# A change to a kernel

A Trainium2 kernel in raw Bass. Each change is traced through the code before it is run; then its result is given, and at the end why.

## The inputs

From the reference program:

~~~python
kernel_name = 'mk_macaron_d2_jaxref_r8_a1f1e8'
~~~

The reference program's inputs, by name, type and shape:

~~~text
L0_attn_x: float32 [4, 1024, 128]
L0_attn_Wq: float32 [128, 128]
L0_attn_Wk: float32 [128, 128]
L0_attn_Wv: float32 [128, 128]
L0_attn_Wo: float32 [128, 128]
L0_ffn_Wr: float32 [128, 4]
L0_ffn_br: float32 [4]
L0_ffn_We1: float32 [4, 128, 512]
L0_ffn_be1: float32 [4, 512]
L0_ffn_We2: float32 [4, 512, 128]
L0_ffn_be2: float32 [4, 128]
L1_attn_Wq: float32 [128, 128]
L1_attn_bq: float32 [128]
L1_attn_Wk: float32 [128, 128]
L1_attn_bk: float32 [128]
L1_attn_Wv: float32 [128, 128]
L1_attn_bv: float32 [128]
L1_attn_Wo: float32 [128, 128]
L1_attn_bo: float32 [128]
L1_attn_beta: float32 [16]
L1_attn_t: float32 [16]
L1_attn_ln_w: float32 [128]
L1_attn_ln_b: float32 [128]
L1_ffn_w_gate: float32 [128, 8]
L1_ffn_w_g: float32 [8, 128, 176]
L1_ffn_w_u: float32 [8, 128, 176]
L1_ffn_w_d: float32 [8, 176, 128]
~~~

## The kernel

This version passes the check below. Parts that the changes do not touch are left out, as marked.

~~~python
from contextlib import ExitStack
import numpy as np
import concourse.bass as bass
from concourse import mybir
F32 = mybir.dt.float32
BF16 = mybir.dt.bfloat16
I32 = mybir.dt.int32
ALU = mybir.AluOpType
ACT = mybir.ActivationFunctionType
AX = mybir.AxisListType
P = 128
B, T, D = 4, 1024, 128
H, DH = 16, 8
TOK = B * T
NT = TOK // P
TT = T // P
HEADS = B * H
CH = 512
# ... lines 19 to 27 left out
RING = 4
SIGN_OFF = 0x7FFFFFFF
class Chain:
    def __init__(self, eng, sem, base=0):
        self.eng, self.sem, self.n = eng, sem, base
# ... lines 33 to 36 left out
class Mem:
    def __init__(self, nc, ctx, tag):
        self.nc, self.ctx, self.tag, self.sems = nc, ctx, tag, []
    def sb(self, name, shape, dt=F32):
        return self.ctx.enter_context(self.nc.sbuf_tensor(f"{self.tag}_{name}", shape, dt))
    def ps(self, name, shape, dt=F32):
        return self.ctx.enter_context(self.nc.psum_tensor(f"{self.tag}_{name}", shape, dt))
    def sem(self, name):
        self.sems.append(self.ctx.enter_context(self.nc.semaphore(f"{self.tag}_{name}")))
        return self.sems[-1]
    def clear_sems(self):
# ... lines 48 to 50 left out
        with self.nc.Block() as block:
            @block.gpsimd
            def _(pool):
                for a, b in zip(starts, ends):
                    self.nc.gpsimd.sem_clear(range(a, b))
def ln_transposed(nc, tag, X, XNT, ident, add_to_x=False):
    with ExitStack() as ctx:
# ... lines 58 to 65 left out
        pt = m.ps("pt", [P, 2, CH])
        stats_done, mv_done, ve_ready, lnv, rs_ready = (m.sem(x) for x in ("stats", "mvs", "ve", "lnv", "rsr"))
        dve_chain, xn_ready, turned, evacuated = (m.sem(x) for x in ("chain", "xnr", "turned", "evac"))
        x_added = m.sem("xadd")
        with nc.Block() as block:
            @block.vector
            def _(dve):
# ... lines 73 to 95 left out
            if add_to_x:
                @block.gpsimd
                def _(pool):
# ... lines 99 to 106 left out
            def _(act):
# ... lines 108 to 118 left out
            def _(pe):
                with pe.Fori(0, NT // 8) as i:
                    for g in range(2):
                        pe.wait_ge(xn_ready, 8 * i + 4 * g + 4)
                        pe.wait_ge(evacuated, 2 * i)
                        for q in range(4):
                            last = nc.tensor.transpose(pt[:, g, q * P:(q + 1) * P], xn[:, g, q, :], ident[:])
# ... lines 126 to 133 left out
def ffn0(nc, tag, X, XNT, ident, rank, w):
    with ExitStack() as ctx:
# ... lines 136 to 143 left out
        top = m.sb("top", [P, NT])
# ... lines 145 to 151 left out
        loaded, routed, chain, mask_ready = (m.sem(x) for x in ("loaded", "routed", "chain", "mask"))
        h_done, relu_done, y_done, added = (m.sem(x) for x in ("h", "relu", "y", "added"))
        with nc.Block() as block:
            @block.sync
            def _(sp):
# ... lines 157 to 163 left out
            def _(pe):
                pe.wait_ge(loaded, 96)
                for k in range(NT):
                    last = nc.tensor.matmul(psr[:, k, :], XNT[:, k * P:(k + 1) * P], wr[:], start=True, stop=True)
# ... lines 168 to 174 left out
                def output(c, e):
                    s = E0 * c + e
                    pe.wait_ge(relu_done, FT0 * s + FT0)
                    if e >= 2:
                        pe.wait_ge(added, 4 * (s - 1))
                    elif not isinstance(c, int):
                        pe.wait_ge(added, 4 * (s - 1))
                    for q in range(4):
                        for j in range(FT0):
                            last = nc.tensor.matmul(psy[:, e % 2, q, :], hid[:, e % 2, j, q * P:(q + 1) * P],
                                                    w2[:, e * FT0 + j, :], start=(j == 0), stop=(j == FT0 - 1))
                    last.then_inc(y_done, 1)
# ... lines 187 to 196 left out
            def _(act):
# ... lines 198 to 213 left out
            def _(dve):
# ... lines 215 to 237 left out
def ffn1(nc, tag, X, XNT, ident, rank, w):
    with ExitStack() as ctx:
# ... lines 240 to 247 left out
        top = m.sb("top", [P, NT])
# ... lines 249 to 257 left out
        identb = m.sb("identb", [P, P], BF16)
# ... lines 259 to 265 left out
        loaded, ident_ready, routed, chain, e2 = (m.sem(x) for x in ("loaded", "identb", "routed", "chain", "e2"))
# ... lines 267 to 269 left out
        with nc.Block() as block:
            @block.sync
            def _(sp):
# ... lines 273 to 278 left out
            def _(pool):
                nc.gpsimd.memset(gate3[:], 0.0).then_inc(cleared, 1)
            @block.tensor
            def _(pe):
                pe.wait_ge(loaded, 80)
                pr_out = psg[:, 0, 0:NT * E1].rearrange("p (k e) -> p k e", e=E1)
                for k in range(NT):
                    last = nc.tensor.matmul(pr_out[:, k, :], XNT[:, k * P:(k + 1) * P], wgate[:],
# ... lines 287 to 290 left out
                for c in range(NCH):
# ... lines 292 to 294 left out
                    for q in range(4):
                        last = nc.tensor.transpose(out[0:96, q * P:(q + 1) * P], gate3[:, 4 * c + q, :], identb[:])
# ... lines 297 to 313 left out
                def output(c, first):
                    pe.wait_ge(hid_done, KT1 * c + KT1)
                    if not first:
                        pe.wait_ge(added, 4 * c)
                    for q in range(4):
                        for k in range(KT1):
                            last = nc.tensor.matmul(psy[:, 0, q, :], hid[:, k, q * P:(q + 1) * P], wd[:, k, :],
                                                    start=(k == 0), stop=(k == KT1 - 1))
                    last.then_inc(y_done, 1)
# ... lines 323 to 328 left out
            def _(act):
# ... lines 330 to 347 left out
            def _(dve):
                nc.vector.tensor_copy(identb[:], ident[:]).then_inc(ident_ready, 1)
                dve.wait_ge(routed, 1)
                link = Chain(dve, chain)
                link(nc.vector.tensor_copy(score[:], psg[:, 0, 0:NT * E1].rearrange("p (k e) -> p k e", e=E1)))
                first_argmax(link, nc, one1, score, top, pref, eq, rank, E1)
                link(nc.vector.scalar_tensor_tensor(rest[:], one1[:], -3.0e38, score[:], ALU.mult, ALU.add))
                first_argmax(link, nc, one2, rest, top2, pref, eq, rank, E1)
                nc.vector.tensor_tensor(pr[:, 0, :], top2[:], top[:], ALU.subtract).then_inc(e2, 1)
# ... lines 357 to 398 left out
def project(nc, tag, XNT, V, qd, kd, w, biased, ones):
    with ExitStack() as ctx:
# ... lines 401 to 406 left out
        parts = m.sb("parts", [P, 2, SPLIT, CH], BF16)
        r1 = m.sb("r1", [P, 2, CH])
        psq = m.ps("psq", [P, 2, CH])
        psv = m.ps("psv", [P, 4, D])
        loaded, q_done, hi_done, r1_done, mid_done, lo_done = (
            m.sem(x) for x in ("loaded", "qd", "hi", "r1", "mid", "lo"))
        stored = [m.sem("stored_q"), m.sem("stored_k")]
        v_done, v_out, ones_set = m.sem("vd"), m.sem("vo"), m.sem("ones")
        loads = 6 if biased else 3
        with nc.Block() as block:
            @block.sync
            def _(sp):
# ... lines 419 to 425 left out
                with sp.Fori(0, B) as b:
                    for half in range(2):
                        for n, dst in enumerate((qd, kd)):
                            sp.wait_ge(lo_done, 4 * b + 2 * half + n + 1)
                            for s in range(SPLIT):
                                sp.dma_start(dst[s, bass.ds(b * H, H), :, half * CH:(half + 1) * CH],
# ... lines 432 to 436 left out
            def _(pe):
                pe.wait_ge(loaded, 16 * loads)
                def chunk(c, first):
                    for n, wT in enumerate((wqT, wkT)):
                        if not first:
                            pe.wait_ge(r1_done, 2 * c - 1 + n)
                        nc.tensor.matmul(psq[:, n, :], wT[:], XNT[:, bass.ds(c * CH, CH)], start=True, stop=True)\
# ... lines 444 to 447 left out
                for c in range(NCH):
                    if c:
                        pe.wait_ge(v_out, 4 * c)
                    for q in range(4):
                        last = nc.tensor.matmul(psv[:, q, :], XNT[:, (4 * c + q) * P:(4 * c + q + 1) * P], wvT[:],
                                                start=True, stop=True)
                    last.then_inc(v_done, 1)
            @block.scalar
            def _(act):
# ... lines 457 to 470 left out
            def _(dve):
# ... lines 472 to 486 left out
                for c in range(NCH):
                    dve.wait_ge(v_done, c + 1)
                    for q in range(4):
                        b, t = c // 2, (4 * c + q) % TT
# ... lines 491 to 498 left out
def project_out(nc, tag, X, F, ident, w, normed):
    with ExitStack() as ctx:
# ... lines 501 to 513 left out
        ptr = m.ps("ptr", [P, 2, CH])
        psy = m.ps("psy", [P, 2, CH])
        loaded, turned, copied, y_done, added, chain, ve_ready, lnv, st, ag, p1, p2 = (
            m.sem(x) for x in ("loaded", "turned", "copied", "yd", "added", "chain", "ve", "lnv", "st", "ag", "p1", "p2"))
        loads = 4 if normed else 1
        with nc.Block() as block:
            @block.sync
            def _(sp):
# ... lines 522 to 527 left out
            def _(pe):
                pe.wait_ge(loaded, 16 * loads)
                def turn(k):
                    if k >= 2:
                        pe.wait_ge(copied, k - 1)
                    nc.tensor.transpose(ptr[:, k % 2, 0:P], F[k], ident[:]).then_inc(turned, 1)
# ... lines 534 to 543 left out
            def _(act):
# ... lines 545 to 549 left out
                if normed:
# ... lines 551 to 553 left out
                    nc.scalar.activation(rs[:], rs[:], ACT.Exp, scale=-0.5).then_inc(lnv, 1)
            @block.vector
            def _(dve):
# ... lines 557 to 566 left out
                with dve.Fori(0, NT) as i:
                    nc.vector.bn_stats(stats[:, i, :], y[:, i, :]).then_inc(st, 1)
                dve.wait_ge(st, NT)
                for i in range(NT):
                    nc.vector.bn_aggr(mv[:, i, :], stats[:, i, :]).then_inc(ag, 1)
                dve.wait_ge(ag, NT)
                nc.vector.tensor_scalar(ve[:], mv[:, :, 1], LN_EPS, None, ALU.add).then_inc(ve_ready, 1)
                dve.wait_ge(ve_ready, 1)
                dve.wait_ge(lnv, 2)
                link = Chain(dve, chain)
                link(nc.vector.tensor_tensor(t1[:], rs[:], rs[:], ALU.mult))
                link(nc.vector.tensor_tensor(t2[:], t1[:], ve[:], ALU.mult))
                link(nc.vector.tensor_scalar(t1[:], t2[:], -0.5, 1.5, ALU.mult, ALU.add))
                link(nc.vector.tensor_tensor(t2[:], rs[:], t1[:], ALU.mult))
                with dve.Fori(0, NT) as k:
                    nc.vector.tensor_scalar(y[:, k, :], y[:, k, :], mv[:, k, 0:1], t2[:, bass.ds(k, 1)],
                                            ALU.subtract, ALU.mult).then_inc(p1, 1)
                dve.wait_ge(p1, NT)
                lwb = lw[:].unsqueeze(1).broadcast_to([P, NT, D])
                lbb = lb[:].unsqueeze(1).broadcast_to([P, NT, D])
                link(nc.vector.tensor_tensor(y[:], y[:], lwb, ALU.mult))
                link(nc.vector.tensor_tensor(X[:], X[:], lbb, ALU.add))
                link(nc.vector.tensor_tensor(X[:], X[:], y[:], ALU.add))
        m.clear_sems()
def load_stacks(eng, Q, K, qd, kd, g, sem):
    for i in range(SPLIT):
        rows = slice(i * SPLIT * DH, (i + 1) * SPLIT * DH)
        eng.dma_start(Q[rows, :], qd[:, g]).then_inc(sem, 16)
        eng.dma_start(K[rows, :], kd[i, g].unsqueeze(0).broadcast_to([SPLIT, DH, T])).then_inc(sem, 16)
STACK_DMAS = 2 * SPLIT
def clear_stacks(eng, Qs, Ks, sem):
    n = 0
    for Q in Qs:
        eng.memset(Q[64:96, :], 0.0).then_inc(sem, 1)
        eng.memset(Q[96:128, :], 0.0).then_inc(sem, 1)
        n += 2
    for K in Ks:
        eng.memset(K[64:96, :], 0.0).then_inc(sem, 1)
        eng.memset(K[96:128, :], 1.0).then_inc(sem, 1)
        n += 2
    return n
def attend_causal(nc, tag, V, F, qd, kd, ident, masks):
    SLOTS = HEADS // 2
# ... lines 610 to 616 stand in the diff
        K = [m.sb(f"K{r}", [P, T], BF16) for r in range(2 * RING)]
        mask_nm = m.sb("mask_nm", [P, P], BF16)
# ... lines 619 to 625 stand in the diff
        rows = m.sb("rows", [2 * SPLIT * TT, P], BF16)
# ... lines 627 to 633 stand in the diff
            m.sem(x) for x in ("loaded", "identb", "cleared", "vhc", "negc"))
        stack_in = [m.sem(f"stack{r}") for r in range(RING)]
        rows_in = [m.sem(f"rowsin{r}") for r in range(RING)]
        max_mm, max_red, parts_ready, rows_turned, rows_sb, chain = (
            m.sem(x) for x in ("maxmm", "maxred", "parts", "rturned", "rsb", "chain"))
        tau_mm, tau_exp, vh_ready, pv_done, o_sb, o_turned, f_done, rz_done = (
            m.sem(x) for x in ("taumm", "tauexp", "vh", "pv", "osb", "oturned", "fd", "rz"))
        PAIR_LOADS = 16 * 2 * STACK_DMAS
# ... lines 642 to 649 stand in the diff
            with eng.Fori(1, SLOTS // UNROLL) as it:
                for j in range(UNROLL):
                    body(it, j)
            for j in range(LT + 1):
                body(SLOTS // UNROLL, j)
        with nc.Block() as block:
            @block.gpsimd
            def _(pool):
                pool.wait_ge(cleared, clear_stacks(nc.gpsimd, Q, K, cleared))
                nc.gpsimd.memset(Vh[:], 0.0).then_inc(vh_cleared, 1)
                pool.wait_ge(vh_cleared, 1)
                def body(it, j):
                    s = at(it, j, LT)
                    if s is None:
                        return
                    if not (isinstance(s, int) and s < 2):
                        pool.wait_ge(pv_done, TT * (s - 1))
                    for u in range(2):
                        nc.gpsimd.tensor_copy(Vh[:, (j - LT) % 2, u, :, 0:DH + 1], V[:, 2 * s + u, :, :])\
                            .then_inc(vh_ready, 1)
                slots(pool, body)
            @block.sync
            def _(sp):
                sp.dma_start(mask_nm[:], masks[0]).then_inc(loaded, 16)
                sp.dma_start(mask_mn[:], masks[1]).then_inc(loaded, 16)
# ... lines 675 to 681 stand in the diff
                    sp.wait_ge(rows_sb, s + 1)
                    for u in range(2):
                        n = SPLIT * TT
                        sp.dma_start(Q[2 * r + u][ONES_ROW:ONES_ROW + SPLIT, :].rearrange("s (t n) -> s t n", n=P),
                                     rows[u * n:(u + 1) * n, :])\
                            .then_inc(rows_in[r], 16)
                load(0, 0, False)
                load(1, 1, False)
                for j in range(UNROLL):
                    load(j + 2, (j + 2) % RING, j + 2 >= RING)
                    send_rows(j, j)
                with sp.Fori(1, SLOTS // UNROLL - 1) as it:
                    for j in range(UNROLL):
                        load(UNROLL * it + j + 2, (j + 2) % RING, True)
                        send_rows(UNROLL * it + j, j)
                for j in range(UNROLL):
                    s = SLOTS - UNROLL + j
                    if s + 2 < SLOTS:
                        load(s + 2, (j + 2) % RING, True)
                    send_rows(s, j)
            @block.tensor
# ... lines 703 to 764 stand in the diff
                    if not (isinstance(s, int) and s < LT + 1):
                        pe.wait_ge(f_done, 2 * (s - LT))
                    nc.tensor.transpose(ptr[:].bitcast(BF16)[:, 0:P], neg[:], identb[:]).then_inc(rows_turned, 1)
                def turn_out(s, rows_before):
                    pe.wait_ge(o_sb, s + 1)
                    if rows_before is not None:
                        pe.wait_ge(rows_sb, rows_before + 1)
                    else:
                        pe.wait_ge(rows_sb, SLOTS)
                        pe.wait_ge(f_done, 2 * s)
                    for c in range(4):
                        last = nc.tensor.transpose(ptr[:, c * P:(c + 1) * P], osb[:, c * P:(c + 1) * P], ident[:])
                    last.then_inc(o_turned, 1)
                def body(it, j):
                    sm, sr, st, so = at(it, j, 0), at(it, j, 1), at(it, j, LT), at(it, j, LT + 1)
                    if sm is not None:
                        pe.wait_ge(stack_in[j % RING], PAIR_LOADS * (it + 1))
# ... lines 782 to 810 stand in the diff
                    if not (isinstance(s, int) and s < 1):
                        act.wait_ge(o_turned, s)
# ... lines 813 to 822 stand in the diff
            def _(dve):
                nc.vector.tensor_copy(identb[:], ident[:]).then_inc(identb_ready, 1)
# ... lines 825 to 846 stand in the diff
                    if n == 0:
                        dve.wait_ge(o_turned, s + 1)
                        if not (isinstance(s, int) and s < 1):
                            dve.wait_ge(f_done, 2 * s)
                        nc.vector.reciprocal(rz[:], o[:, :, :, DH]).then_inc(rz_done, 1)
                    else:
# ... lines 853 to 881 stand in the diff
    SLOTS = HEADS * TT // 2
    PER = TT // 2
    UNROLL = PER * RING
    LS, LT, LE, LP = 4, 6, 6, 7
    SC = DH ** -0.5
    EDGE = 8
    CUT = 25 * T // 32
    with ExitStack() as ctx:
        m = Mem(nc, ctx, tag)
        Q = [m.sb(f"Q{r}", [P, T], BF16) for r in range(RING)]
        K = [m.sb(f"K{r}", [P, T], BF16) for r in range(RING)]
        identb = m.sb("identb", [P, P], BF16)
        Vh = m.sb("Vh", [P, 2, TT, 32])
        parh = m.sb("parh", [P, RING, 2])
        mx = m.sb("mx", [P, 2, TT])
        rem = m.sb("rem", [P, TT])
        neg3 = m.sb("neg3", [P, SPLIT, TT], BF16)
        rows = m.sb("rows", [SPLIT * TT, P], BF16)
        pt = [m.sb(f"pt{r}", [P, 2, T]) for r in range(4)]
        sg = [m.sb(f"sg{r}", [P, 2, T]) for r in range(4)]
        shifted = m.sb("shifted", [P, 2, CUT])
        osb = m.sb("osb", [P, CH])
        rz = m.sb("rz", [P, 4, 4])
        fw = m.sb("fw", [P, 4, 4, DH])
        pm = m.ps("pm", [P, T])
        pa = m.ps("pa", [P, T])
        pb = m.ps("pb", [P, T])
        po = m.ps("po", [P, CH])
        ptr = m.ps("ptr", [P, CH])
        identb_ready, cleared, vh_cleared = (m.sem(x) for x in ("identb", "cleared", "vhc"))
        stack_in = [m.sem(f"stack{r}") for r in range(RING)]
        rows_in = [m.sem(f"rowsin{r}") for r in range(RING)]
        max_mm, max_red, parts_ready, rows_turned, rows_sb, chain = (
            m.sem(x) for x in ("maxmm", "maxred", "parts", "rturned", "rsb", "chain"))
        abs_mm, abs_done, shift_done, sq_pool, sq_dve, ln_done, sig_done = (
            m.sem(x) for x in ("absmm", "abs", "shift", "sqp", "sqd", "ln", "sig"))
        tau_mm, tau_exp, vh_ready, par_ready, pv_done, o_sb, o_turned, f_done, rz_done, weighed = (
            m.sem(x) for x in ("taumm", "tauexp", "vh", "par", "pv", "osb", "oturned", "fd", "rz", "weighed"))
        HEAD_LOADS = 16 * STACK_DMAS
        def at(it, j, lag):
            s = UNROLL * it + (j - lag)
            return None if isinstance(s, int) and not 0 <= s < SLOTS else s
        def head(it, j, lag):
            return RING * it + (j - lag) // PER
        def slots(eng, body):
            for j in range(UNROLL):
                body(0, j)
            with eng.Fori(1, SLOTS // UNROLL) as it:
                for j in range(UNROLL):
                    body(it, j)
            for j in range(LP + 2):
                body(SLOTS // UNROLL, j)
        def some(x, least=1):
            return not (isinstance(x, int) and x < least)
        with nc.Block() as block:
            @block.gpsimd
            def _(pool):
                pool.wait_ge(cleared, clear_stacks(nc.gpsimd, Q, K, cleared))
                nc.gpsimd.memset(Vh[:], 0.0).then_inc(vh_cleared, 1)
                pool.wait_ge(vh_cleared, 1)
                def body(it, j):
                    s = at(it, j, LS)
                    if s is None:
                        return
                    h = head(it, j, LS)
                    if (j - LS) % PER == 0:
                        if some(h, 2):
                            pool.wait_ge(pv_done, PER * (h - 1))
                        nc.gpsimd.tensor_copy(parh[:, ((j - LS) // PER) % RING, :], par[:, h, :])\
                            .then_inc(par_ready, 1)
                        nc.gpsimd.tensor_copy(Vh[:, ((j - LS) // PER) % 2, :, 0:DH + 1], V[:, h, :, :])\
                            .then_inc(vh_ready, 1)
# ... lines 954 to 968 left out
            def _(sp):
                sp.wait_ge(cleared, 4 * RING)
                def load(h, r, wait):
                    if wait:
                        sp.wait_ge(tau_mm, TT * (h - RING) + TT)
                    load_stacks(sp, Q[r], K[r], qd, kd, h, stack_in[r])
                def send_rows(h, r):
                    sp.wait_ge(rows_sb, h + 1)
                    sp.dma_start(Q[r][ONES_ROW:ONES_ROW + SPLIT, :].rearrange("s (t n) -> s t n", n=P),
# ... lines 978 to 993 left out
            def _(pe):
                pe.wait_ge(identb_ready, 1)
                def scores(out, lhsT, rhs, t, rows_, sem):
                    for lo in range(0, T, CH):
                        last = nc.tensor.matmul(out[:, lo:lo + CH], lhsT[0:rows_, t * P:(t + 1) * P],
                                                rhs[0:rows_, lo:lo + CH], start=True, stop=True)
                    last.then_inc(sem, 1)
                def weigh(it, j, s, i):
                    h, k, r = head(it, j, LP), (j - LP) % PER, (j - LP) % 4
                    t = 2 * k + i
                    if i == 0:
                        pe.wait_ge(tau_exp, 2 * s + 2)
                        pe.wait_ge(sig_done, s + 1)
                    if t == 0:
                        pe.wait_ge(vh_ready, h + 1)
                        if some(h):
                            pe.wait_ge(o_sb, h)
                    for q, (wts, half) in enumerate(((pt[r], 0), (pt[r], 1), (sg[r], 0), (sg[r], 1))):
                        last = nc.tensor.matmul(po[32 * q:32 * q + 32, :], Vh[:, ((j - LP) // PER) % 2, t, :],
                                                wts[:, i, half * CH:(half + 1) * CH],
                                                start=(t == 0), stop=(t == TT - 1))
                    if i:
                        last.then_inc(pv_done, 1)
                def body(it, j):
                    sm, ss, st, sp_ = at(it, j, 0), at(it, j, LS), at(it, j, LT), at(it, j, LP)
                    rm, rs, rt = (((j - lag) // PER) % RING for lag in (0, LS, LT))
                    if sm is not None and j % PER == 0:
                        pe.wait_ge(stack_in[rm], HEAD_LOADS * (it + 1))
                    if st is not None and (j - LT) % PER == 0:
                        pe.wait_ge(rows_in[rt], 16 * (it + (j - LT) // PER // RING + 1))
                    for i in range(2):
                        if sm is not None:
                            if some(2 * sm + i):
                                pe.wait_ge(max_red, 2 * sm + i)
                            scores(pm, Q[rm], K[rm], 2 * (j % PER) + i, 96, max_mm)
                        if ss is not None:
                            if some(2 * ss + i):
                                pe.wait_ge(abs_done, 2 * ss + i)
                            scores(pa, K[rs], Q[rs], 2 * ((j - LS) % PER) + i, 96, abs_mm)
                        if i and sp_ is not None:
                            weigh(it, j, sp_, 0)
                        if st is not None:
                            if some(2 * st + i):
                                pe.wait_ge(tau_exp, 2 * st + i)
                            scores(pb, K[rt], Q[rt], 2 * ((j - LT) % PER) + i, P, tau_mm)
                        if i and sp_ is not None:
                            weigh(it, j, sp_, 1)
                    if j % PER == 0 and at(it, j, 1) is not None:
                        h = head(it, j, 1)
                        pe.wait_ge(parts_ready, h + 1)
                        if some(h, 2):
                            pe.wait_ge(f_done, h - 1)
                        nc.tensor.transpose(ptr[:].bitcast(BF16)[0:SPLIT * TT, 0:P],
                                            neg3[:].rearrange("p s t -> p (s t)"), identb[:])\
                            .then_inc(rows_turned, 1)
                    if (j - LP - 1) % PER == PER - 1 and at(it, j, LP + 1) is not None:
                        h = head(it, j, LP + 1)
                        pe.wait_ge(o_sb, h + 1)
                        if isinstance(h, int) and h + 3 > HEADS:
                            pe.wait_ge(rows_sb, HEADS)
                            pe.wait_ge(f_done, h)
                        else:
                            pe.wait_ge(rows_sb, h + 2)
                        for c in range(4):
                            last = nc.tensor.transpose(ptr[:, c * P:(c + 1) * P], osb[:, c * P:(c + 1) * P],
                                                       ident[:])
                        last.then_inc(o_turned, 1)
                slots(pe, body)
            @block.scalar
            def _(act):
                nc.scalar.preload_act_table_set("natural_log_exp_and_others")
                def body(it, j):
                    st, se, so = at(it, j, LT), at(it, j, LE), at(it, j, LP + 1)
                    for i in range(2):
                        if st is not None:
                            act.wait_ge(tau_mm, 2 * st + i + 1)
                            if i == 0 and some(st, 4):
                                act.wait_ge(pv_done, st - 3)
                            nc.scalar.activation(pt[(j - LT) % 4][:, i, :], pb[:], ACT.Exp, scale=SC)\
                                .then_inc(tau_exp, 1)
                        if i == 0 and so is not None and (j - LP - 1) % PER == PER - 1:
                            h = head(it, j, LP + 1)
                            act.wait_ge(pv_done, PER * h + PER)
                            if some(h):
                                act.wait_ge(o_turned, h)
                            nc.scalar.activation(osb[:], po[:], ACT.Copy).then_inc(o_sb, 1)
                        if se is not None:
# ... lines 1081 to 1088 left out
                            else:
                                act.wait_ge(ln_done, se + 1)
                                nc.scalar.activation(buf[:], buf[:], ACT.Exp, scale=-1.0).then_inc(sig_done, 1)
                slots(act, body)
            @block.vector
            def _(dve):
                nc.vector.tensor_copy(identb[:], ident[:]).then_inc(identb_ready, 1)
                def part(it, j, n):
                    if j % PER or at(it, j, 1) is None:
                        return
                    h, top = head(it, j, 1), mx[:, ((j - 1) // PER) % 2, :]
                    if n == 0:
                        dve.wait_ge(max_red, TT * h + TT)
                        if some(h):
                            dve.wait_ge(rows_turned, h)
                        nc.vector.tensor_scalar(neg3[:, 0, :], top, -1.0, None, ALU.mult).then_inc(chain, 1)
                    else:
                        dve.wait_ge(chain, 4 * h + n)
                    if n == 1:
                        nc.vector.scalar_tensor_tensor(rem[:], top, -1.0, neg3[:, 0, :], ALU.mult, ALU.subtract)\
                            .then_inc(chain, 1)
                    if n == 2:
                        nc.vector.tensor_copy(neg3[:, 1, :], rem[:]).then_inc(chain, 1)
                    if n == 3:
                        nc.vector.tensor_tensor(rem[:], rem[:], neg3[:, 1, :], ALU.subtract).then_inc(chain, 1)
                    if n == 4:
                        nc.vector.tensor_copy(neg3[:, 2, :], rem[:]).then_inc(parts_ready, 1)
                def output(it, j, n):
                    if (j - LP - 2) % PER != PER - 1 or at(it, j, LP + 2) is None:
                        return
                    h = head(it, j, LP + 2)
                    o = ptr[:].rearrange("p (c q k) -> p c q k", c=4, q=4)
                    if n == 0:
                        dve.wait_ge(o_turned, h + 1)
                        if some(h):
                            dve.wait_ge(weighed, h)
                        nc.vector.reciprocal(rz[:], o[:, :, :, DH]).then_inc(rz_done, 1)
                    if n == 1:
                        dve.wait_ge(rz_done, h + 1)
                        if some(h):
                            dve.wait_ge(f_done, h)
                        nc.vector.tensor_tensor(fw[:], o[:, :, :, 0:DH], rz[:].unsqueeze(3).broadcast_to([P, 4, 4, DH]),
                                                ALU.mult).then_inc(weighed, 1)
                    if n == 2:
                        dve.wait_ge(weighed, h + 1)
                        nc.vector.tensor_tensor(F[:, :, h, :].rearrange("p (s c) d -> p s c d", s=2),
                                                fw[:, :, 0:2, :].rearrange("p c s d -> p s c d"),
                                                fw[:, :, 2:4, :].rearrange("p c s d -> p s c d"), ALU.add)\
                            .then_inc(f_done, 1)
                def body(it, j):
                    sm, ss = at(it, j, 0), at(it, j, LS)
                    part(it, j, 0)
                    for i in range(2):
                        if sm is not None:
                            t = 2 * (j % PER) + i
                            dve.wait_ge(max_mm, 2 * sm + i + 1)
                            nc.vector.tensor_reduce(mx[:, (j // PER) % 2, t:t + 1], pm[:], AX.X, ALU.max)\
                                .then_inc(max_red, 1)
                        part(it, j, 2 * i + 1)
                        output(it, j, 2 * i)
                        if ss is not None:
                            dve.wait_ge(abs_mm, 2 * ss + i + 1)
                            if i == 0 and some(ss, 4):
                                dve.wait_ge(pv_done, ss - 3)
# ... lines 1153 to 1172 left out
def load_sharpness(nc, tag, par, beta, t):
    with ExitStack() as ctx:
# ... lines 1175 to 1177 left out
        loaded, chain = m.sem("loaded"), m.sem("chain")
        with nc.Block() as block:
            @block.sync
            def _(sp):
# ... lines 1182 to 1184 left out
            def _(dve):
# ... lines 1186 to 1194 left out
def program(nc, x, out, w, stop=99):
# ... lines 1196 to 1199 left out
    with ExitStack() as ctx:
        m = Mem(nc, ctx, "all")
        X = m.sb("X", [P, NT, D])
        XNT = m.sb("XNT", [P, TOK])
# ... lines 1204 to 1209 left out
        with nc.Block() as block:
            @block.sync
            def _(sp):
# ... lines 1213 to 1217 left out
        F = XNT[:].rearrange("p (t h d) -> p t h d", h=HEADS, t=TT)
        l0 = {k[3:]: v for k, v in w.items() if k.startswith("f0_")}
        a0 = {k[3:]: v for k, v in w.items() if k.startswith("a0_")}
# ... lines 1221 to 1244 left out
        with nc.Block() as block:
            @block.sync
            def _(sp):
# ... lines 1248 to 1271 left out
    for part in range(SPLIT):
# ... lines 1273 to 1288 left out
~~~

## The check

Each version is built for the chip and then run in the instruction-level simulator with its race detector on. The run must end, and the outputs must be finite and agree with the reference within bounds. A version can fail by a data race, a semaphore race, a deadlock, NaN or inf, wrong values, a read of memory that it has not written, or a refusal by the build. The simulator fills memory that was never written with NaN and refuses most reads of bytes that still belong to an earlier tile.

## Change 1, to the kernel above

~~~diff
--- before.py
+++ after.py
@@ -610,7 +610,10 @@
     UNROLL = RING
     LT = 2
     SC = DH ** -0.5
-    ORDER = [t for k in range(TT // 2) for t in (k, TT - 1 - k)]
+    MAXIMA = [(u, t, half) for u in range(2) for t in range(TT) for half in range(2) if half * CH < (t + 1) * P]
+    WEIGHTS = [(u, t, half) for t in range(TT) for u in range(2) for half in range(2) if t * P < (half + 1) * CH]
+    NP = len(MAXIMA)
+    done = [1 + max(y for y, (_, t, _) in enumerate(WEIGHTS) if t == k) for k in range(TT)]
     with ExitStack() as ctx:
         m = Mem(nc, ctx, tag)
         Q = [m.sb(f"Q{r}", [P, T], BF16) for r in range(2 * RING)]
@@ -619,7 +622,7 @@
         mask_mn = m.sb("mask_mn", [P, P], BF16)
         identb = m.sb("identb", [P, P], BF16)
         Vh = m.sb("Vh", [P, 2, 2, TT, 32])
-        mx = m.sb("mx", [P, 2, 2, TT])
+        mx = m.sb("mx", [P, 2, 2, 2, TT])
         rem = m.sb("rem", [P, 2, TT])
         neg = m.sb("neg", [P, P], BF16)
         neg3 = neg[:, 0:2 * SPLIT * TT].rearrange("p (u s t) -> p u s t", u=2, s=SPLIT)
@@ -627,7 +630,8 @@
         pt = m.sb("pt", [P, 2, 2, T])
         osb = m.sb("osb", [P, CH])
         rz = m.sb("rz", [P, 4, 4])
-        sc = m.ps("sc", [P, 3, T])
+        pm = m.ps("pm", [P, 3, CH])
+        pb = m.ps("pb", [P, 3, CH])
         po = m.ps("po", [P, CH])
         ptr = m.ps("ptr", [P, CH])
         loaded, identb_ready, cleared, vh_cleared, neg_cleared = (
@@ -642,8 +646,9 @@
         def at(it, j, lag):
             s = UNROLL * it + (j - lag)
             return None if isinstance(s, int) and not 0 <= s < SLOTS else s
-        def buffer(j, x, weights):
-            return (32 * j + 2 * x + weights) % 3
+        def wait_from(eng, sem, value):
+            if not (isinstance(value, int) and value <= 0):
+                eng.wait_ge(sem, value)
         def slots(eng, body):
             for j in range(UNROLL):
                 body(0, j)
@@ -675,7 +680,7 @@
                 sp.wait_ge(cleared, 8 * RING)
                 def load(s, r, wait):
                     if wait:
-                        sp.wait_ge(tau_mm, 16 * (s - RING) + 16)
+                        sp.wait_ge(tau_mm, NP * (s - RING) + NP)
                     for u in range(2):
                         load_stacks(sp, Q[2 * r + u], K[2 * r + u], qd, kd, 2 * s + u, stack_in[r])
                 def send_rows(s, r):
@@ -703,62 +708,45 @@
             def _(pe):
                 pe.wait_ge(loaded, 32)
                 pe.wait_ge(identb_ready, 1)
-                def scores_max(it, j, x):
-                    s, st = at(it, j, 0), at(it, j, LT)
-                    t, u = ORDER[x // 2], x % 2
-                    r, w, out = 2 * (j % RING) + u, (t + 1) * P, sc[:, buffer(j, x, 0), :]
-                    if st is None or isinstance(st, int) and st == 0:
-                        need = 16 * s + (x - 2 if x or j else 0)
-                        if need > 0:
-                            pe.wait_ge(max_red, need)
-                        if st is not None and x >= 2:
-                            pe.wait_ge(tau_exp, x - 1)
-                    elif x == 0 and j == 0:
-                        pe.wait_ge(max_red, 16 * s)
-                    else:
-                        pe.wait_ge(tau_exp, 16 * st + x - (2 if x == 1 and j == 0 else 1))
-                    for lo in range(0, w, CH):
-                        hi = min(lo + CH, w)
-                        nc.tensor.matmul(out[:, lo:hi], Q[r][0:96, t * P:(t + 1) * P], K[r][0:96, lo:hi],
-                                         start=True, stop=(hi < w))
-                    nc.tensor.matmul(out[:, w - P:w], identb[:], mask_nm[:], start=False, stop=True)\
-                        .then_inc(max_mm, 1)
-                def scores_tau(it, j, x):
-                    s, sm = at(it, j, LT), at(it, j, 0)
-                    t, u = ORDER[x // 2], x % 2
-                    r, lo, out = 2 * ((j - LT) % RING) + u, t * P, sc[:, buffer(j, x, 1), :]
-                    if sm is None:
-                        pe.wait_ge(max_red, 16 * SLOTS)
-                        pe.wait_ge(tau_exp, 16 * s + x - (2 if x or j else 0))
-                    elif x or j:
-                        pe.wait_ge(max_red, 16 * sm + x)
-                    else:
-                        pe.wait_ge(tau_exp, 16 * s)
-                    for a in range(lo // CH * CH, T, CH):
-                        a0 = max(a, lo)
-                        last = nc.tensor.matmul(out[:, a0:a + CH], K[r][:, t * P:(t + 1) * P], Q[r][:, a0:a + CH],
-                                                start=True, stop=(a > lo))
-                        if a <= lo:
-                            last = nc.tensor.matmul(out[:, lo:lo + P], identb[:], mask_mn[:], start=False, stop=True)
+                def scores_max(s, j, y):
+                    u, t, half = MAXIMA[y]
+                    r, lo, hi = 2 * (j % RING) + u, half * CH, min((half + 1) * CH, (t + 1) * P)
+                    diagonal = hi == (t + 1) * P
+                    wait_from(pe, max_red, NP * s + y - 2)
+                    out = pm[:, y % 3, :]
+                    last = nc.tensor.matmul(out[:, 0:hi - lo], Q[r][0:96, t * P:(t + 1) * P], K[r][0:96, lo:hi],
+                                            start=True, stop=not diagonal)
+                    if diagonal:
+                        last = nc.tensor.matmul(out[:, hi - lo - P:hi - lo], identb[:], mask_nm[:],
+                                                start=False, stop=True)
+                    last.then_inc(max_mm, 1)
+                def scores_tau(s, j, y):
+                    u, t, half = WEIGHTS[y]
+                    r, lo, hi = 2 * (j % RING) + u, max(half * CH, t * P), (half + 1) * CH
+                    diagonal = lo == t * P
+                    wait_from(pe, tau_exp, NP * s + y - 2)
+                    out = pb[:, y % 3, :]
+                    last = nc.tensor.matmul(out[:, lo % CH:CH], K[r][:, t * P:(t + 1) * P], Q[r][:, lo:hi],
+                                            start=True, stop=not diagonal)
+                    if diagonal:
+                        last = nc.tensor.matmul(out[:, lo % CH:lo % CH + P], identb[:], mask_mn[:],
+                                                start=False, stop=True)
                     last.then_inc(tau_mm, 1)
-                def weigh(s, j, k):
-                    t = ORDER[k]
-                    pe.wait_ge(tau_exp, 16 * s + 2 * k + 2)
-                    if k == 0:
+                def weigh(s, j, t):
+                    pe.wait_ge(tau_exp, NP * s + done[t])
+                    if t == 0:
                         pe.wait_ge(vh_ready, 2 * s + 2)
                         if not (isinstance(s, int) and s < 1):
                             pe.wait_ge(o_sb, s)
                     for u in range(2):
-                        for odd in range(2):
-                            c0 = (t + 1 - odd) // 2
-                            if c0 == TT // 2:
+                        for half in range(2):
+                            lo, hi = max(half * CH, t * P), (half + 1) * CH
+                            if lo >= hi:
                                 continue
-                            q = 2 * u + odd
-                            wts = pt[:, u, k % 2, :].rearrange("p (c h n) -> p c h n", h=2, n=P)[:, c0:, odd, :]
-                            final = [o for o in ORDER if (o + 1 - odd) // 2 < TT // 2][-1]
-                            last = nc.tensor.matmul(po[32 * q:32 * q + 32, c0 * P:CH].rearrange("p (c n) -> p c n", n=P),
-                                                    Vh[:, j % 2, u, t, :], wts,
-                                                    start=(k == 0), stop=(t == final))
+                            q = 2 * u + half
+                            last = nc.tensor.matmul(po[32 * q:32 * q + 32, lo - half * CH:CH],
+                                                    Vh[:, j % 2, u, t, :], pt[:, u, t % 2, lo:hi],
+                                                    start=(t == 0), stop=(lo + P == hi))
                     last.then_inc(pv_done, 1)
                 def turn_rows(s):
                     pe.wait_ge(parts_ready, s + 1)
@@ -782,29 +770,28 @@
                     if st is not None:
                         jt = j - LT
                         pe.wait_ge(rows_in[jt % RING], 32 * (it + jt // RING + 1))
-                    for x in range(16):
+                    for y in range(NP):
                         if sm is not None:
-                            scores_max(it, j, x)
-                        if x == 6 and sr is not None:
+                            scores_max(sm, j, y)
+                        if y == 9 and sr is not None:
                             turn_rows(sr)
                         if st is not None:
-                            scores_tau(it, j, x)
-                            if x % 2 and x >= 3:
-                                weigh(st, j - LT, x // 2 - 1)
-                        if x == 10 and so is not None:
+                            scores_tau(st, j - LT, y)
+                            if y - 2 in done:
+                                weigh(st, j - LT, done.index(y - 2))
+                        if y == 15 and so is not None:
                             turn_out(so, sr)
                     if st is not None:
                         weigh(st, j - LT, TT - 1)
                 slots(pe, body)
             @block.scalar
             def _(act):
-                def exp_tau(s, j, x):
-                    k, u = divmod(x, 2)
-                    t = ORDER[k]
-                    act.wait_ge(tau_mm, 16 * s + x + 1)
-                    if k >= 2 or not (isinstance(s, int) and s < 1):
-                        act.wait_ge(pv_done, TT * s + k - 1)
-                    nc.scalar.activation(pt[:, u, k % 2, t * P:T], sc[:, buffer(j, x, 1), t * P:T], ACT.Exp, scale=SC)\
+                def exp_tau(s, y):
+                    u, t, half = WEIGHTS[y]
+                    lo, hi = max(half * CH, t * P), (half + 1) * CH
+                    act.wait_ge(tau_mm, NP * s + y + 1)
+                    wait_from(act, pv_done, TT * s + t - 1)
+                    nc.scalar.activation(pt[:, u, t % 2, lo:hi], pb[:, y % 3, lo % CH:CH], ACT.Exp, scale=SC)\
                         .then_inc(tau_exp, 1)
                 def copy_out(s):
                     act.wait_ge(pv_done, TT * s + TT)
@@ -813,10 +800,10 @@
                     nc.scalar.activation(osb[:], po[:], ACT.Copy).then_inc(o_sb, 1)
                 def body(it, j):
                     st, so = at(it, j, LT), at(it, j, LT + 1)
-                    for x in range(16):
+                    for y in range(NP):
                         if st is not None:
-                            exp_tau(st, j, x)
-                        if x == 0 and so is not None:
+                            exp_tau(st, y)
+                        if y == 0 and so is not None:
                             copy_out(so)
                 slots(act, body)
             @block.vector
@@ -825,22 +812,24 @@
                 nc.vector.memset(neg[:], 0.0).then_inc(neg_cleared, 1)
                 dve.wait_ge(neg_cleared, 1)
                 def part(s, j, n):
-                    top = mx[:, (j - 1) % 2]
+                    far, top = mx[:, (j - 1) % 2, 1], mx[:, (j - 1) % 2, 0]
                     if n == 0:
-                        dve.wait_ge(max_red, 16 * s + 16)
-                        if not (isinstance(s, int) and s < 1):
-                            dve.wait_ge(rows_turned, s)
+                        dve.wait_ge(max_red, NP * s + NP)
+                        nc.vector.tensor_tensor(top[:, :, TT // 2:], top[:, :, TT // 2:], far[:, :, TT // 2:], ALU.max)\
+                            .then_inc(chain, 1)
+                    else:
+                        dve.wait_ge(chain, 5 * s + n)
+                    if n == 1:
+                        wait_from(dve, rows_turned, s)
                         nc.vector.tensor_scalar(neg3[:, :, 0, :], top, -1.0, None, ALU.mult).then_inc(chain, 1)
-                    else:
-                        dve.wait_ge(chain, 4 * s + n)
-                    if n == 1:
+                    if n == 2:
                         nc.vector.scalar_tensor_tensor(rem[:], top, -1.0, neg3[:, :, 0, :], ALU.mult, ALU.subtract)\
                             .then_inc(chain, 1)
-                    if n == 2:
+                    if n == 3:
                         nc.vector.tensor_copy(neg3[:, :, 1, :], rem[:]).then_inc(chain, 1)
-                    if n == 3:
+                    if n == 4:
                         nc.vector.tensor_tensor(rem[:], rem[:], neg3[:, :, 1, :], ALU.subtract).then_inc(chain, 1)
-                    if n == 4:
+                    if n == 5:
                         nc.vector.tensor_copy(neg3[:, :, 2, :], rem[:]).then_inc(parts_ready, 1)
                 def output(s, n):
                     o = ptr[:].rearrange("p (c q k) -> p c q k", c=4, q=4)
@@ -853,29 +842,30 @@
                         u = n - 1
                         dve.wait_ge(rz_done, s + 1)
                         nc.vector.tensor_tensor(
-                            F[:, :, 2 * s + u, :].rearrange("p (c h) d -> p c h d", h=2),
+                            F[:, :, 2 * s + u, :].rearrange("p (h c) d -> p c h d", h=2),
                             o[:, :, 2 * u:2 * u + 2, 0:DH],
                             rz[:, :, 2 * u:2 * u + 2].unsqueeze(3).broadcast_to([P, 4, 2, DH]), ALU.mult)\
                             .then_inc(f_done, 1)
                 def body(it, j):
                     sm, sr, so = at(it, j, 0), at(it, j, 1), at(it, j, LT + 1)
-                    for x in range(16):
-                        if x < 5 and sr is not None:
-                            part(sr, j, x)
+                    for y in range(NP):
+                        if y < 6 and sr is not None:
+                            part(sr, j, y)
                         if sm is not None:
-                            t, u = ORDER[x // 2], x % 2
-                            dve.wait_ge(max_mm, 16 * sm + x + 1)
-                            nc.vector.tensor_reduce(mx[:, j % 2, u, t:t + 1], sc[:, buffer(j, x, 0), 0:(t + 1) * P],
+                            u, t, half = MAXIMA[y]
+                            dve.wait_ge(max_mm, NP * sm + y + 1)
+                            nc.vector.tensor_reduce(mx[:, j % 2, half, u, t:t + 1],
+                                                    pm[:, y % 3, 0:min(CH, (t + 1) * P - half * CH)],
                                                     AX.X, ALU.max).then_inc(max_red, 1)
-                        if x == 7 and sr is not None:
+                        if y == 11 and sr is not None:
                             dve.wait_ge(rows_turned, sr + 1)
                             if not (isinstance(sr, int) and sr < 1):
                                 jr = j - 2
                                 dve.wait_ge(rows_in[jr % RING], 32 * (it + jr // RING + 1))
                             nc.vector.tensor_copy(rows[:], ptr[:].bitcast(BF16)[0:2 * SPLIT * TT, 0:P])\
                                 .then_inc(rows_sb, 1)
-                        if 11 <= x < 14 and so is not None:
-                            output(so, x - 11)
+                        if 17 <= y < 20 and so is not None:
+                            output(so, y - 17)
                 slots(dve, body)
         m.clear_sems()
 def attend_both(nc, tag, V, F, par, qd, kd, ident):
~~~

### Trace

1. Hunks in order, all in `attend_causal`.
 - Constants: `ORDER` goes; `MAXIMA`, `WEIGHTS`, `NP` and `done` arrive.
 - `mx` gains a half axis: [P, 2, 2, 2, TT].
 - PSUM: `sc` [P,3,T] becomes `pm` and `pb`, each [P,3,CH].
 - `buffer` goes; `wait_from` arrives.
 - `load`: the wait on `tau_mm` becomes `NP * (s - RING) + NP`.
 - PE: `scores_max`, `scores_tau` and `weigh` are rewritten (`max_red`, `tau_exp`, `max_mm`, `tau_mm`, `pv_done`, `po`).
 - PE body: loop over `range(NP)`; `turn_rows` at y 9, `turn_out` at y 15, `weigh` by `done`.
 - ACT: `exp_tau` and its loop.
 - DVE: `part` has six steps and `chain` counts 5 per slot; the `F` view changes; the loop and its positions move.

2. PSUM space. `pm` is 3 × 2 KiB and `pb` is 3 × 2 KiB, with `po` and `ptr` at one bank each: 8 banks, the same as 6 + 1 + 1 before. Each `pm[:, y % 3, :]` is exactly one bank, so no matmul output crosses a bank. The space fits.

3. The lists. `MAXIMA`: half 0 for every t, half 1 when 512 < (t+1)·128, so t ≥ 4. That is 12 per u and 24 in all. `WEIGHTS`: half 0 when t < 4, half 1 always, in order t, u, half. So t=0 holds y 0–3, t=1 4–7, t=2 8–11, t=3 12–15, t=4 16–17, t=5 18–19, t=6 20–21, t=7 22–23: also 24. NP = 24 serves both. `done` = [4, 8, 12, 16, 18, 20, 22, 24].

4. Is the bank reuse guarded? The global index is g = 24s + y, and 24 % 3 = 0, so the earlier user of a bank is g − 3. Its reader makes the count g − 2, which is what `wait_from(pe, max_red, NP * s + y - 2)` and the `tau_exp` twin demand. For s=0, y=0..2 the value is ≤ 0 and the bank has had no user in this loop. In the dynamic loop the smallest tau value is 24·2 − 2, positive.

5. Are the diagonal masks placed correctly? Max, t=3, half 0: lo 0, hi 512 = 4·128, diagonal, mask at 384:512. t=4, half 0: hi 512 ≠ 640, no mask; half 1: lo 512, hi 640, mask at 0:128. Tau, t=5: lo 640, columns 128:512, width 384 against `Q[r][:, 640:1024]`, also 384, mask at 128:256. The second matmul has `start=False` on columns the first just set. The Trainium skill's PSUM page says a matmul without first_mm adds where the bit is set, so the mask adds.

6. `exp_tau` overwrites `pt[:, u, t % 2, lo:hi]`, last read by weigh(t − 2). The count after that is 8s + t − 1, equal to `TT * s + t - 1`. For t=0 of slot s this is 8(s−1)+7, weigh(6) of the slot before, provided each slot adds eight increments. That proviso needs counting.

7. Which weighs are issued per slot? The body says `if y - 2 in done: weigh(st, j - LT, done.index(y - 2))` for `y in range(NP)`, so y − 2 runs from −2 to 21. Hits: y=6 gives t=0, y=10 t=1, y=14 t=2, y=18 t=3, y=20 t=4, y=22 t=5. The value 22 (t=6) needs y=24, outside `range(24)`. After the loop comes only `weigh(st, j - LT, TT - 1)`, t=7. Could another line issue t=6? The PE body is printed whole around the loop, and it has no other call. So t=6 is skipped and `last.then_inc(pv_done, 1)` fires seven times per slot.

8. Consequence, run by hand. Slot 0 weights run in body it=0, j=2. ACT for t=6 needs `pv_done` ≥ 5 and for t=7 ≥ 6; weighs 0..5 supply 6 after y=22. PE issues y=23 after `tau_exp` ≥ 21, then weigh(7), which needs `tau_exp` ≥ 24, and that comes. `pv_done` ends at 7.

9. Body j=3: ACT runs `exp_tau(1, 0)`: `tau_mm` ≥ 25, `pv_done` ≥ 8 + 0 − 1 = 7, passes, giving `tau_exp` 25. Then y=0 with so=0 calls `copy_out(0)`: `act.wait_ge(pv_done, TT * s + TT)`, i.e. 8. The count is 7.

10. Can PE bring the eighth? In slot 1 PE issues tau y=3 (needs 24+3−2 = 25) and then at y=4 needs `tau_exp` ≥ 26. That requires `exp_tau(1, 1)`, which is behind `copy_out(0)` in ACT's program. PE's next `weigh` stands at y=6, after that wait, and itself has `pe.wait_ge(o_sb, s)` with s=1, which only `copy_out(0)` raises. The cycle is closed: ACT waits for `pv_done` 8, PE waits for `tau_exp` 26. No other printed line in this function increments `pv_done`.

11. Does anything stop it before that point? DVE `part`: n=0 writes `top[:, :, 4:]` from `far[:, :, 4:]`, both written for t ≥ 4 in both u; the `max_red` wait of 24s+24 covers the reduces. Entries of `far` below 4 are never read. `chain` gets increments at n=0..4, matching `5 * s + n`. n=1 waits for `rows_turned` before overwriting `neg3`. `mx` slot (j−1)%2 is read while j%2 is written, and the chain waits finish those reads before reuse.

12. Could rows block slot 1 earlier? The parts finish at y ≤ 5, and PE's `turn_rows` sits at y=9, after maxima that need reduces only through y=6. DVE's copy at y=11 follows reduce 11, whose matmul comes after `turn_rows`. In body j=1 no tau work exists, so `rows_in` for slot 0 arrives before j=2.

13. Remaining places. `load` uses 24 per slot, matching the `tau_mm` increments. The `F` view `(h c)` gives tile 4·half + c, matching `po` quadrant 2u+half and chunk c. `po` groups start at t=0 in each quadrant over all 512 columns. `Vh` indices keep `(j - LT) % 2`. None of these fails before step 9.

14. Weighing. The missing weigh for t=6 would also omit key tile 6 from the sums, but no output can be produced: the hang comes at the first `copy_out`, on every schedule. The forecast is that the kernel stops in slot 1 of the causal attention with ACT and PE waiting on each other.

Verdict before the run: it deadlocks (chance of passing: 2 in 100).

### Result

The version deadlocked.

~~~text
DeadlockException: Deadlock detected!
simulate(): machine quiescent with 29 timeline(s) still parked — deadlock:
  core 0 I-16764: parked on SemWait { wait: SyncWait { sync_type: semaphore, id: 163, ant_name: Some("a2_pv"), wait_mode: sem_ge_reg, wait_value: None, wait_reg: Some("Pool_tmp_1829") }, receive_overhead_ns: 8 }
  core 0 I-2000: parked on SemWait { wait: SyncWait { sync_type: semaphore, id: 158, ant_name: Some("a2_rsb"), wait_mode: sem_ge_imm, wait_value: Some(3), wait_reg: None }, receive_overhead_ns: 0 }
  core 0 I-2590: parked on SemWait { wait: SyncWait { sync_type: semaphore, id: 161, ant_name: Some("a2_tauexp"), wait_mode: sem_ge_imm, wait_value: Some(26), wait_reg: None }, receive_overhead_ns: 29 }
  core 0 I-4040: parked on SemWait { wait: SyncWait { sync_type: semaphore, id: 163, ant_name: Some("a2_pv"), wait_mode: sem_ge_imm, wait_value: Some(8), wait_reg: None }, receive_overhead_ns: 8 }
[cut]
~~~

## Trying a fix

Step 7 found the fault: key tile 6 is never weighed. The message agrees with steps 9 and 10: `a2_pv` waits at 8 for ACT's `copy_out(0)`, and `a2_tauexp` at 26 for PE. The repair must issue `weigh` for `TT - 2` before `TT - 1`.

~~~diff
--- before.py
+++ after.py
@@ -783,4 +783,5 @@
                             turn_out(so, sr)
                     if st is not None:
+                        weigh(st, j - LT, TT - 2)
                         weigh(st, j - LT, TT - 1)
                 slots(pe, body)
~~~

After y=23 PE weighs tile 6, needing `tau_exp` 24s+22, then tile 7, needing 24s+24. ACT's last exponentials need only `pv_done` 8s+6, which the weighs through tile 5 give, so no new cycle arises. Eight increments per slot satisfy `copy_out`, Pool and the `pt` reuse. The remaining risk is a wrong value or race in the reordered output that the hang hid; the printed layouts and counts agree. Chance of passing: 92 in 100.

The patched version passed the check.

The run confirms that the hang is gone and that the values agree; the patched version was not run on a chip. The patch cures the fault: each slot now gives the eight increments that `TT * s + TT` counts. The only wait it adds is the one inside `weigh`, for `tau_exp` 24s+22, and it drops no part of the change. Tile 6 is weighed in the tail, after the last score, with no score issued between it and tile 7. No other printed place needs the same repair.

## Why change 1 failed

The rule is the code's own count: every wait on `pv_done` in `attend_causal` multiplies the slot by `TT`, so each slot has to issue eight weighs. Before the change, `x // 2 - 1` for odd x from 3 to 15 gave positions 0 to 6 of `ORDER`, and the tail gave position 7: eight in all. Because the shortfall lies in that count, a chip would hang as well (not run).

The trace in hindsight. The forecast was right. Step 7 decided it by running `y - 2` up to 21 against the 22 in `done`; steps 9 and 10 gave both parked waits in advance. The result bears out step 12: the rows path did not block earlier, since the parked `a2_rsb` wait is for 3, the send of slot 2. Step 14's omitted sum for t = 6 belongs to the same fault, and the patched version issues that weigh.

To carry over. When delayed work is triggered by matching a shifted loop index against a computed list, list the matches up to the last index plus the tail, and compare the number issued per slot with the constant the waits multiply by.
